# A change to a kernel

A Trainium2 kernel in Tile. Each change is traced through the code before it is run; then its result is given, and at the end why.

## The kernel

This version passes the check below. Parts that the changes do not touch are left out, as marked.

~~~python
import math
from contextlib import ExitStack
import concourse.bass as bass
import concourse.tile as tile
from concourse import mybir
from concourse._compat import with_exitstack
F32 = mybir.dt.float32
I32 = mybir.dt.int32
AF = mybir.ActivationFunctionType
ALU = mybir.AluOpType
AX = mybir.AxisListType
PSUM = bass.MemoryType.PSUM
DRAM = bass.MemoryType.DRAM
# ... lines 14 to 21 stand in the diff
NB = 3
CH = 512
EPS = 1e-5
def _rows(ap, n, width):
    return bass.AP(tensor=ap.tensor, offset=ap.offset, ap=[[0, n], [1, width]])
@with_exitstack
def gnn_mix_moe_kernel(ctx: ExitStack, tc: tile.TileContext, a: dict, out: bass.AP):
    nc = tc.nc
    N = a["x"].shape[0]
    T = a["src_t"].shape[1]
# ... lines 32 to 38 stand in the diff
        return min(CH, N - c * CH)
# ... lines 40 to 94 stand in the diff
            nc.scalar.dma_start(t_, src)
            return t_
        w_g1 = load("w_g1", [P, 2, 2 * MUL], a["W_g1"].rearrange("(k p) f -> p k f", p=P))
        w_g2 = load("w_g2", [P, 2, 2 * MUL], a["W_g2"].rearrange("(k p) f -> p k f", p=P))
        b_g1 = load("b_g1", [P, 2], a["b_g1"])
        b_g2 = load("b_g2", [P, 2], a["b_g2"])
# ... lines 101 to 105 left out
        b_nd0 = load("b_nd0", [P, MUL], _rows(a["b_nd0"], P, MUL))
        w_s1 = load("w_s1", [P, 2, HID], a["W_s1"][0 : 2 * MUL, :].rearrange("(k p) f -> p k f", p=P))
        w_v = load("w_v", [P, 4, D], a["W_v"].rearrange("(k p) f -> p k f", p=P))
        w_out = load("w_out", [P, 4, D], a["W_out"].rearrange("(k p) f -> p k f", p=P))
        b_add = load("b_add", [P, D], _rows(a["b_out"], P, D))
# ... lines 111 to 119 left out
        for s, name in enumerate(("W_qT", "W_kT")):
            wt = load(name, [P, 4, D], a[name].rearrange("(k p) f -> p k f", p=P), work, "wide")
            wr = w.tile([P, 4, NH * FD], F32, name=f"w_r{s}")
            for k2 in range(2):
                ps = psum.tile([P, 2, NH * FD], F32, name="ps_r", tag="mm")
                for kk in range(2):
                    kb = 2 * k2 + kk
                    for hp in range(4):
                        nc.tensor.matmul(
                            ps[:, kk, hp * 2 * FD : (hp + 1) * 2 * FD],
                            wt[:, hp, kb * P : (kb + 1) * P], r2, start=True, stop=True,
                        )
                nc.vector.tensor_copy(wr[:, 2 * k2 : 2 * k2 + 2, :], ps)
# ... lines 133 to 167 stand in the diff
            cols = slice(c * CH, c * CH + m)
            sq = work.tile([P, 3, CH], F32, name="sq", tag="wide")
# ... lines 170 to 176 stand in the diff
            hT = work.tile([P, 2, CH], F32, name="hT", tag="pair")
            for f in range(2):
                ps = psum.tile([P, CH], F32, name="ps_g1", tag="mm")
                nc.tensor.matmul(ps[:, :m], w_g1[:, 0, f * P : (f + 1) * P], xT[:, 0, cols], start=True, stop=False)
                nc.tensor.matmul(ps[:, :m], w_g1[:, 1, f * P : (f + 1) * P], n1[:, cols], start=False, stop=True)
                with tc.issue_after(rooted.ins):
                    nc.scalar.activation(hT[:, f, :m], ps[:, :m], AF.Silu, bias=b_g1[:, f : f + 1])
            xg = work.tile([P, 4, CH], F32, name="xg", tag="wide")
            for f in range(2):
                ps = psum.tile([P, CH], F32, name="ps_g2", tag="mm")
                for k in range(2):
                    nc.tensor.matmul(
                        ps[:, :m], w_g2[:, k, f * P : (f + 1) * P], hT[:, k, :m], start=(k == 0), stop=(k == 1)
                    )
                if f == 0:
                    nc.vector.tensor_scalar(xg[:, 0, :m], ps[:, :m], b_g2[:, 0:1], None, op0=ALU.add)
# ... lines 193 to 197 left out
            ps = psum.tile([P, CH], F32, name="ps_p0", tag="mm")
# ... lines 199 to 201 left out
            for t in tiles_of(c):
# ... lines 203 to 205 left out
                ps = psum.tile([P, HID + 3 * MUL], F32, name="ps_p1", tag="mm")
                nc.tensor.matmul(ps[:n, :HID], p0[:, lo : lo + n], w_s1p, start=True, stop=True)
                for b in range(3):
                    nc.tensor.matmul(
                        ps[:n, HID + b * P : HID + (b + 1) * P], xT[:, 1 + b, t * P : t * P + n], w_pre1,
                        start=True, stop=True,
                    )
                nc.scalar.copy(r[:n, : HID + 3 * MUL], ps[:n])
                ps = psum.tile([P, D], F32, name="ps_nd", tag="mm")
                for b in range(4):
                    nc.tensor.matmul(
                        ps[:n, b * P : (b + 1) * P], xg[:, b, lo : lo + n], w_nd0 if b == 0 else w_nd1,
                        start=True, stop=True,
                    )
                x0 = HID + 3 * MUL
                nc.vector.tensor_add(r[:n, x0 : x0 + MUL], ps[:n, :MUL], b_nd0[:n])
                nc.scalar.copy(r[:n, x0 + MUL :], ps[:n, MUL:])
# ... lines 223 to 229 stand in the diff
            mapped = nc.scalar.activation(e, e, AF.Exp)
            nc.vector.scalar_tensor_tensor(dst, ps, 0.0, e, op0=ALU.max, op1=ALU.add)
            return mapped
        GH = 4
        KVW = GH * HD + GH
        ps_kv = [psum_z.tile([P, GH * HD + 1], F32, name=f"ps_kv{g}") for g in range(2)]
        for t in range(NT):
            n = tn(t)
            rows = slice(t * P, t * P + n)
            ps_k = psum.tile([P, NH * FD], F32, name="ps_k", tag="mm")
            for k in range(4):
                nc.tensor.matmul(ps_k[:n], xT[:, k, rows], w_rk[:, k, :], start=(k == 0), stop=(k == 3))
            ps_v = psum.tile([P, D], F32, name="ps_v", tag="mm")
            for k in range(4):
                nc.tensor.matmul(ps_v[:n], xT[:, k, rows], w_v[:, k, :], start=(k == 0), stop=(k == 3))
# ... lines 245 to 262 left out
        for c in range(NCH):
            m = cn(c)
            cols = slice(c * CH, c * CH + m)
            qf = work.tile([P, 2, CH], F32, name="qf", tag="pair")
            for g in range(2):
                ps = psum.tile([P, CH], F32, name="ps_q", tag="mm")
                for k in range(4):
                    nc.tensor.matmul(
                        ps[:, :m], w_rq[:, k, g * P : (g + 1) * P], xT[:, k, cols], start=(k == 0), stop=(k == 3)
                    )
                mapped = feature_map(qf[:, g, :m], ps[:, :m], P, m)
            for t in tiles_of(c):
                n = tn(t)
                lo = t * P - c * CH
                ps = psum_z.tile([P, 2, 512], F32, name="ps_z")
                for g in range(2):
                    nc.tensor.matmul(ps[:n, g, :KVW], qf[:, g, lo : lo + n], kv[:, g, :], start=True, stop=True)
                rn = work.tile([P, 2, GH, 1], F32, name="rn")
                nc.vector.tensor_scalar(rn[:n, :, :, 0], ps[:n, :, GH * HD : KVW], 1e-6, None, op0=ALU.add)
                nc.vector.reciprocal(rn[:n], rn[:n])
                z = work.tile([P, 2, GH, HD], F32, name="z", tag="one")
                nc.vector.tensor_mul(
# ... lines 285 to 290 stand in the diff
                    nc.tensor.transpose(pt[:, b, :n], zf[:n, b * P : (b + 1) * P], ident[:n, :n])
                zT = work.tile([P, 4, P], F32, name="zT")
                nc.scalar.copy(zT[:, :, :n], pt[:, :, :n])
# ... lines 294 to 426 stand in the diff
        w_o0 = w.tile([P, MUL], F32, name="w_o0")
        nc.scalar.dma_start(w_o0, a["W_o0"])
        w_o1 = w.tile([P, MUL], F32, name="w_o1")
        nc.scalar.dma_start(w_o1, a["W_o1"])
        last = [(c + 2) * P - 1 for c in range(3)]
        w_gate = w.tile([P, 3, NE], F32, name="w_gate")
        for c in range(3):
            nc.scalar.dma_start(w_gate[:, c, :], _rows(a["Wg"][last[c] : last[c] + 1, :], P, NE))
        b_gate = w.tile([P, NE], F32, name="b_gate")
        nc.scalar.dma_start(b_gate, _rows(a["bg"], P, NE))
        b_h = w.tile([P, NE * NL * 4], F32, name="b_h")
# ... lines 438 to 463 stand in the diff
        xs = dram.tile([N, D], F32, name="xs")
        mv = w.tile([P, NT, 2], F32, name="mv3")
        nc.vector.memset(mv, 1.0)
        rs = w.tile([P, NT], F32, name="rs3")
        f3 = w.tile([P, NT, 3], F32, name="f3")
# ... lines 469 to 481 stand in the diff
                for b in range(4):
# ... lines 483 to 489 stand in the diff
            nc.scalar.activation(rs, mv[:, :, 1], AF.Sqrt, bias=eps)
            nc.vector.reciprocal(rs, rs)
            for c in range(3):
                nc.vector.tensor_sub(f3[:, :, c], base[:, :, last[c]], mv[:, :, 0])
                nc.vector.tensor_mul(f3[:, :, c], f3[:, :, c], rs)
            def over_e(v):
                return v.unsqueeze(2).to_broadcast([P, NT, NE])
            def over_t(v):
                return v.unsqueeze(1).to_broadcast([P, NT, NE])
# ... lines 499 to 505 left out
            def first_largest(g, k):
                top = w.tile([P, NT], F32, name=f"top{k}")
                nc.vector.tensor_reduce(top, g, AX.X, ALU.max)
                hot = w.tile([P, NT, NE], F32, name=f"hot{k}")
                nc.vector.tensor_tensor(hot, g, over_e(top), op=ALU.is_equal)
                nc.vector.tensor_mul(hot, hot, over_t(order))
                at = w.tile([P, NT], F32, name=f"at{k}")
# ... lines 513 to 526 left out
            ps_c = psum.tile([P, NT, NE], F32, name="ps_c", tag="mm")
            nc.tensor.matmul(ps_c, after, both, start=True, stop=True)
            ps_n = psum.tile([P, NT, NE], F32, name="ps_n", tag="mm")
# ... lines 530 to 538 left out
            held = w.tile([P, NE, NT], F32, name="held")
            nc.vector.tensor_copy(held, ps_n.rearrange("p t e -> p e t"))
            upto = w.tile([P, NE, NT], F32, name="upto")
# ... lines 542 to 548 left out
            tiles = w.tile([P, NE], F32, name="tiles")
            nc.vector.tensor_reduce(tiles, more, AX.X, ALU.add)
            first = w.tile([P, NE], F32, name="first")
# ... lines 552 to 559 left out
            slot = w.tile([P, 2, NT], F32, name="slot")
# ... lines 561 to 563 left out
            slot_i = w.tile([P, 2, NT], I32, name="slot_i")
            nc.vector.tensor_copy(slot_i, slot)
            at_i = w.tile([P, 2, NT], I32, name="at_i")
# ... lines 567 to 571 left out
            begun = w.tile([P, NS, NE], F32, name="begun")
# ... lines 573 to 581 left out
            same = w.tile([P, NS], F32, name="same")
# ... lines 583 to 595 left out
            for k in range(2):
                for t0 in range(0, NT, 5):
                    ts = slice(t0, t0 + 5)
# ... lines 599 to 618 left out
            share = w.tile([P, NS], F32, name="share")
            nc.vector.tensor_copy(share, ps_i[:, 1, :])
            of = w.tile([P, NS], F32, name="of")
            nc.vector.tensor_scalar(of, ps_i[:, 0, :], -1.0, 0.0, op0=ALU.add, op1=ALU.max)
            in_at = w.tile([P, NS], I32, name="in_at")
            nc.vector.tensor_copy(in_at, of)
            none = w.tile([P, NS], F32, name="none")
            nc.vector.tensor_scalar(none, ps_i[:, 0, :], 0.0, float(2 * NT * P), op0=ALU.is_equal, op1=ALU.mult)
            nc.vector.tensor_add(none, none, of)
            out_at = w.tile([P, NS], I32, name="out_at")
            nc.vector.tensor_copy(out_at, none)
# ... lines 630 to 636 stand in the diff
            nc.vector.tensor_mul(part, hot2, over_e(pr[:, 1, :]))
            nc.vector.tensor_add(mask, mask, part)
            for t in range(NT):
                n = tn(t)
                pm = psum.tile([NE, P], F32, name="ps_m", tag="mm")
                nc.tensor.matmul(pm[:, :n], mask[:n, t, :], ident[:n, :n], start=True, stop=True)
                mT = work.tile([NE, P], F32, name="mT")
                nc.scalar.copy(mT[:, :n], pm[:, :n])
                pb = psum.tile([P, D], F32, name="ps_b", tag="mm")
                nc.tensor.matmul(pb[:n], mT[:, :n], b_o, start=True, stop=True)
                nc.vector.tensor_add(base[:n, t, :], base[:n, t, :], pb[:n])
                nc.scalar.dma_start(out[t * P : t * P + n, :], base[:n, t, :])
        hp = c3.enter_context(tc.tile_pool(name="hp", bufs=3))
        def gather(dst, src, at, j, bound):
            nc.gpsimd.indirect_dma_start(
                out=dst, out_offset=None, in_=src,
                in_offset=bass.IndirectOffsetOnAxis(ap=at[:, j : j + 1], axis=0),
# ... lines 654 to 663 left out
        def transposed(xg):
            ps = psum_y.tile([P, 4, P], F32, name="ps_x", tag="x")
# ... lines 666 to 676 left out
        for j in range(NS):
# ... lines 678 to 683 left out
            bias = hp.tile([P, NL * 4], F32, name="bias")
# ... lines 685 to 688 left out
            for l in range(NL):
                pss = [psum.tile([P, P], F32, name=f"ps_f{f}", tag="mm") for f in range(4)]
# ... lines 691 to 695 left out
                h2 = hp.tile([P, 4, P], F32, name="h")
# ... lines 697 to 730 left out
def _lay_out(inputs):
# ... lines 732 to 736 left out
    E = i["src"].shape[0]
    T = -(-E // (P * G)) * G
# ... lines 739 to 751 left out
        "src_t": by_tile(i["src"]),
        "dst_t": by_tile(i["dst"]),
        "src_row": padded(i["src"]),
        "sh_t": by_tile(i["edge_attr_4"]),
# ... lines 756 to 793 left out
~~~

## The check

Each version is built for the chip and then run in the instruction-level simulator with its race detector on. The run must end, and the outputs must be finite and agree with the reference within bounds. A version can fail by a data race, a semaphore race, a deadlock, NaN or inf, wrong values, a read of memory that it has not written, or a refusal by the build. The simulator fills memory that was never written with NaN and refuses most reads of bytes that still belong to an earlier tile. Tile gives a tile its slot at its first write; tiles of one tag take their slots in the order in which the code first writes them, while other ready work may be reordered; a deadlock over slots is found when the kernel is built.

## Change 1, to the kernel above

~~~diff
--- before.py
+++ after.py
@@ -14,8 +14,10 @@
 P = 128
 D = 512
 MUL = 128
+PR = 2
 G = 4
-NACC = 2
+REC = 40
+CT = 28
 HID = 32
 NH, HD, FD = 8, 64, 32
 NE, NL = 8, 3
@@ -32,7 +34,8 @@
     NT = (N + P - 1) // P
     NCH = (N + CH - 1) // CH
     NS = (2 * N - NE) // P + NE
-    NPAD = (N + P + P - 1) // P * P
+    NPR = (T * P - NT) // (PR * P) + NT
+    NQ = (NPR * PR + G - 1) // G
     def tn(t):
         return min(P, N - t * P)
     def cn(c):
@@ -40,55 +43,170 @@
     def tiles_of(c):
         return range(c * CH // P, c * CH // P + (cn(c) + P - 1) // P)
     const = ctx.enter_context(tc.tile_pool(name="const", bufs=1))
-    keep = ctx.enter_context(tc.tile_pool(name="keep", bufs=1))
     dram = ctx.enter_context(tc.tile_pool(name="dram", bufs=1, space=DRAM))
-    base = keep.tile([P, NT, D], F32, name="base")
-    nc.vector.memset(base[:, NT - 1, :], 0.0)
-    for t in range(NT):
-        nc.sync.dma_start(base[: tn(t), t, :], a["x"][t * P : t * P + tn(t), :])
     jp = const.tile([P, P], I32, name="jp")
     nc.gpsimd.iota(jp, pattern=[[1, P]], base=0, channel_multiplier=-1)
     ident = const.tile([P, P], F32, name="ident")
     nc.vector.tensor_scalar(ident, jp, 0.0, None, op0=ALU.is_equal)
-    before = const.tile([P, P], F32, name="before")
-    nc.vector.tensor_scalar(before, jp, 0.0, None, op0=ALU.is_lt)
+    after = const.tile([P, P], F32, name="after")
+    nc.vector.tensor_scalar(after, jp, 0.0, None, op0=ALU.is_gt)
+    ones = const.tile([P, P], F32, name="ones")
+    nc.vector.memset(ones, 1.0)
     eps = const.tile([P, 1], F32, name="eps")
     nc.vector.memset(eps, EPS)
     half = const.tile([P, 1], F32, name="half")
     nc.vector.memset(half, 0.5)
+    pair_tile = const.tile([P, NPR], I32, name="pair_tile")
     rows_d = dram.tile([N, HID + 3 * MUL], F32, name="rows_d")
     rows_s = dram.tile([N, 3 * MUL + D], F32, name="rows_s")
-    acc = [dram.tile([NPAD, D], F32, name=f"acc{k}") for k in range(NACC)]
+    recs = dram.tile([NQ * G * P, REC], F32, name="recs")
     w_rows = [dram.tile([NE * P, 4 * D], F32, name=f"w_rows{l}") for l in range(NL + 1)]
-    def layer_norm_stats(pool):
-        mv = pool.tile([P, NT, 2], F32, name="mv")
-        nc.vector.memset(mv, 1.0)
-        for t in range(NT):
-            n = tn(t)
-            st = pool.tile([P, 6], F32, name="bn", bufs=3)
-            nc.vector.bn_stats(st[:n], base[:n, t, :])
-            nc.vector.bn_aggr(mv[:n, t, :], st[:n])
-        rs = pool.tile([P, NT], F32, name="rs")
-        nc.scalar.activation(rs, mv[:, :, 1], AF.Sqrt, bias=eps)
-        nc.vector.reciprocal(rs, rs)
-        return mv, rs
-    def normalise(dst, t, mv, rs):
-        n = tn(t)
+    def counted(pool, name, pattern, shape, base=0, channel=0):
+        i_ = pool.tile(shape, I32, name=f"{name}_i")
+        nc.gpsimd.iota(i_, pattern=pattern, base=base, channel_multiplier=channel)
+        f_ = pool.tile(shape, F32, name=name)
+        nc.vector.tensor_copy(f_, i_)
+        return f_
+    def waits_for(ins, other):
+        tc.add_manual_dep(
+            ins.ins, other.ins.name,
+            mybir.DependencyInfo(mybir.DependencyClass.Sync, mybir.DependencyReason.DATA),
+            reason="rows at places known on the chip alone",
+        )
+    lane = counted(const, "lane", [[1, P]], [P, P])
+    with ExitStack() as c1:
+        srt = c1.enter_context(tc.tile_pool(name="srt", bufs=1))
+        chk = c1.enter_context(tc.tile_pool(name="chk", bufs=2))
+        w = c1.enter_context(tc.tile_pool(name="w1", bufs=1))
+        psum = c1.enter_context(tc.tile_pool(name="psum1", bufs=4, space=PSUM))
+        c0 = c1.enter_context(ExitStack())
+        psum_h = c0.enter_context(tc.tile_pool(name="psum_h", bufs=2, space=PSUM))
+        tmp = c0.enter_context(tc.tile_pool(name="tmp", bufs=1))
+        to_i = srt.tile([P, T], I32, name="to_i")
+        nc.sync.dma_start(to_i, a["src_t"])
+        of_i = srt.tile([P, T], I32, name="of_i")
+        nc.sync.dma_start(of_i, a["dst_t"])
+        w_f1 = srt.tile([P, HID], F32, name="w_f1")
+        for r in range(4):
+            nc.sync.dma_start(w_f1[r * HID : (r + 1) * HID, :], a["W_f1"])
+        sh = srt.tile([P, T, 4], F32, name="sh")
+        nc.sync.dma_start(sh, a["sh_t"])
+        zw = NQ * G * REC // 10
+        zero = tmp.tile([P, zw], F32, name="zero")
+        nc.vector.memset(zero, 0.0)
+        flat = recs.rearrange("s f -> (s f)")
+        cleared = [
+            nc.gpsimd.dma_start(
+                flat[k * P * zw : (k + 1) * P * zw].rearrange("(p f) -> p f", p=P), zero
+            )
+            for k in range(10)
+        ]
+        in_tile_i = tmp.tile([P, T], I32, name="in_tile_i")
+        nc.vector.tensor_single_scalar(in_tile_i, to_i, 7, op=ALU.arith_shift_right)
+        in_tile = tmp.tile([P, T], F32, name="in_tile")
+        nc.vector.tensor_copy(in_tile, in_tile_i)
+        to_f = tmp.tile([P, T], F32, name="to_f")
+        nc.vector.tensor_copy(to_f, to_i)
+        local = srt.tile([P, T], F32, name="local")
+        nc.vector.scalar_tensor_tensor(local, in_tile, -float(P), to_f, op0=ALU.mult, op1=ALU.add)
+        one_t = tmp.tile([P, T], F32, name="one_t")
+        nc.vector.memset(one_t, 1.0)
+        hot = tmp.tile([P, NT, T], F32, name="hot")
+        upto = tmp.tile([P, NT, T], F32, name="upto")
+        for b in range(NT):
+            nc.vector.tensor_scalar(hot[:, b, :], in_tile, float(b), None, op0=ALU.is_equal)
+            nc.vector.tensor_tensor_scan(
+                upto[:, b, :], one_t, hot[:, b, :], 0.0, op0=ALU.mult, op1=ALU.add
+            )
+        sums = tmp.tile([P, NT], F32, name="sums")
+        nc.vector.tensor_copy(sums, upto[:, :, T - 1])
+        ps_c = psum.tile([P, NT], F32, name="ps_c", tag="mm")
+        nc.tensor.matmul(ps_c, after, sums, start=True, stop=True)
+        ps_n = psum.tile([P, NT], F32, name="ps_n", tag="mm")
+        nc.tensor.matmul(ps_n, ones, sums, start=True, stop=True)
+        many_i = tmp.tile([P, NT], I32, name="many_i")
+        nc.vector.tensor_scalar(many_i, ps_n, float(PR * P - 1), None, op0=ALU.add)
+        nc.vector.tensor_single_scalar(many_i, many_i, 8, op=ALU.arith_shift_right)
+        many = tmp.tile([P, NT], F32, name="many")
+        nc.vector.tensor_copy(many, many_i)
+        first = srt.tile([P, NT], F32, name="first")
+        nc.vector.tensor_tensor_scan(first, one_t[:, :NT], many, 0.0, op0=ALU.mult, op1=ALU.add)
+        nc.vector.tensor_sub(first, first, many)
+        from_ = tmp.tile([P, NT], F32, name="from_")
+        nc.vector.scalar_tensor_tensor(from_, first, float(PR * P), ps_c, op0=ALU.mult, op1=ALU.add)
+        nc.vector.tensor_single_scalar(from_, from_, -1.0, op=ALU.add)
+        for b in range(NT):
+            nc.vector.scalar_tensor_tensor(
+                upto[:, b, :], upto[:, b, :], from_[:, b : b + 1], hot[:, b, :], op0=ALU.add, op1=ALU.mult
+            )
+        slot = tmp.tile([P, T], F32, name="slot")
+        nc.vector.tensor_reduce(slot, upto.rearrange("p b t -> p t b"), AX.X, ALU.add)
+        slot_i = tmp.tile([P, T], I32, name="slot_i")
+        nc.vector.tensor_copy(slot_i, slot)
+        at_i = srt.tile([P, T], I32, name="at_i")
         nc.vector.tensor_scalar(
-            dst[:n], base[:n, t, :], mv[:n, t, 0:1], rs[:n, t : t + 1],
-            op0=ALU.subtract, op1=ALU.mult,
+            at_i, slot_i, P - 1, 2, op0=ALU.bitwise_and, op1=ALU.logical_shift_left
         )
-    def transpose_rows(dst, src, t, psum):
-        n = tn(t)
-        ps = psum.tile([P, 4, P], F32, name="ps_t", tag="mm")
-        for b in range(4):
-            nc.tensor.transpose(ps[:, b, :n], src[:n, b * P : (b + 1) * P], ident[:n, :n])
-        nc.scalar.copy(dst[:, :, t * P : t * P + n], ps[:, :, :n])
-    with ExitStack() as c1:
-        w = c1.enter_context(tc.tile_pool(name="w1", bufs=1))
+        which = tmp.tile([P, T], I32, name="which")
+        nc.vector.tensor_scalar(
+            which, slot_i, 7, G - 1, op0=ALU.arith_shift_right, op1=ALU.bitwise_and
+        )
+        nc.vector.tensor_tensor(at_i, at_i, which, op=ALU.bitwise_or)
+        nc.vector.tensor_single_scalar(which, slot_i, -G * P, op=ALU.bitwise_and)
+        nc.vector.tensor_tensor(at_i, at_i, which, op=ALU.bitwise_or)
+        placed = []
+        fresh = None
+        for c in range(T // CT):
+            ts = slice(c * CT, (c + 1) * CT)
+            ea = chk.tile([P, CT // 4 * P], F32, name="ea")
+            for r in range(4):
+                e0 = (c * CT + r * (CT // 4)) * P
+                nc.sync.dma_start(
+                    ea[r * HID : (r + 1) * HID, :], a["edge_attr"][:, e0 : e0 + CT // 4 * P]
+                )
+            rec = chk.tile([P, CT, REC], F32, name="rec")
+            reci = rec.bitcast(I32)
+            nc.vector.tensor_copy(rec[:, :, 0:4], sh[:, ts, :])
+            nc.vector.tensor_copy(reci[:, :, 4], of_i[:, ts])
+            nc.vector.tensor_copy(reci[:, :, 5], to_i[:, ts])
+            nc.vector.tensor_copy(rec[:, :, 6], local[:, ts])
+            nc.vector.memset(rec[:, :, 7], 0.0)
+            for h in range(2):
+                ps = psum_h.tile([P, 2, 512], F32, name="ps_h1")
+                for i in range(CT // 4):
+                    for r in range(2):
+                        rows = slice((2 * h + r) * HID, (2 * h + r + 1) * HID)
+                        nc.tensor.matmul(
+                            ps[:, r, i * HID : (i + 1) * HID], ea[rows, i * P : (i + 1) * P], w_f1[rows, :],
+                            start=True, stop=True,
+                        )
+                cw = CT // 4 * HID
+                sp = chk.tile([P, 2, cw], F32, name="sp1")
+                nc.scalar.activation(sp, ps[:, :, :cw], AF.Abs)
+                nc.scalar.activation(sp, sp, AF.Exp, scale=-1.0)
+                fresh = nc.scalar.activation(sp, sp, AF.Ln, bias=half, scale=0.5)
+                for r in range(2):
+                    i0 = (2 * h + r) * (CT // 4)
+                    nc.vector.scalar_tensor_tensor(
+                        rec[:, i0 : i0 + CT // 4, 8:], ps[:, r, :cw].rearrange("p (i f) -> p i f", f=HID), 0.0,
+                        sp[:, r, :].rearrange("p (i f) -> p i f", f=HID), op0=ALU.max, op1=ALU.add,
+                    )
+            for i in range(CT):
+                t = c * CT + i
+                put = nc.gpsimd.indirect_dma_start(
+                    out=recs[:, :], out_offset=bass.IndirectOffsetOnAxis(ap=at_i[:, t : t + 1], axis=0),
+                    in_=rec[:, i, :], in_offset=None,
+                )
+                placed.append(put)
+        for put in placed:
+            for z in cleared:
+                waits_for(put, z)
+            tc.declare_no_dep(put.ins, group="put", reason="edges have places of their own")
+            tc.add_to_no_dep_group("put", put.ins)
+        c0.close()
+        lnp = c1.enter_context(tc.tile_pool(name="lnp", bufs=4))
         big = c1.enter_context(tc.tile_pool(name="big1", bufs=1))
         work = c1.enter_context(tc.tile_pool(name="work1", bufs=2))
-        psum = c1.enter_context(tc.tile_pool(name="psum1", bufs=4, space=PSUM))
         psum_z = c1.enter_context(tc.tile_pool(name="psum_z", bufs=1, space=PSUM))
         def load(name, shape, src, pool=w, tag=None):
             t_ = pool.tile(shape, F32, name=name, tag=tag or name)
@@ -133,35 +251,35 @@
             w_r.append(wr)
         w_rq, w_rk = w_r
         xT = big.tile([P, 4, N], F32, name="xT")
-        mv, rs = layer_norm_stats(w)
         for t in range(NT):
             n = tn(t)
+            rows = slice(t * P, t * P + n)
+            x = lnp.tile([P, D], F32, name="x")
+            nc.sync.dma_start(x[:n], a["x"][rows, :])
+            st = lnp.tile([P, 6], F32, name="bn")
+            nc.vector.bn_stats(st[:n], x[:n])
+            mv = lnp.tile([P, 2], F32, name="mv")
+            nc.vector.bn_aggr(mv[:n], st[:n])
+            rs = lnp.tile([P, 1], F32, name="rs")
+            nc.scalar.activation(rs[:n], mv[:n, 1:2], AF.Ln, bias=eps[:n])
+            fresh = nc.scalar.activation(rs[:n], rs[:n], AF.Exp, scale=-0.5)
             xn = work.tile([P, D], F32, name="xn")
-            normalise(xn, t, mv, rs)
-            added = nc.gpsimd.tensor_add(base[:n, t, :], base[:n, t, :], b_add[:n])
-            nc.vector.tensor_add(base[:n, t, :], base[:n, t, :], xn[:n])
-            transpose_rows(xT, xn, t, psum)
-        zero = w.tile([P, 2 * D], F32, name="zero")
-        nc.gpsimd.memset(zero, 0.0)
-        with tc.issue_after(added.ins):
-            for k in range(NACC):
-                r0 = N if k == 0 else 0
-                while r0 < NPAD:
-                    left = NPAD - r0
-                    n, r = (min(2 * P, left), 2) if left % 2 == 0 else (1, 1)
-                    nc.gpsimd.dma_start(
-                        acc[k][r0 : r0 + n, :].rearrange("(p r) d -> p (r d)", r=r),
-                        zero[: n // r, : r * D],
-                    )
-                    r0 += n
-        with tc.issue_after(added.ins):
-            for e in range(NE):
-                for l in range(NL + 1):
-                    src = a["Wh"][e, l] if l < NL else a["Wo"][e]
-                    nc.gpsimd.dma_start(
-                        w_rows[l][e * P : (e + 1) * P, :].rearrange("p (k f) -> p k f", k=4),
-                        src.rearrange("(k p) f -> p k f", p=P),
-                    )
+            nc.vector.tensor_scalar(
+                xn[:n], x[:n], mv[:n, 0:1], rs[:n], op0=ALU.subtract, op1=ALU.mult
+            )
+            nc.vector.tensor_add(x[:n], x[:n], xn[:n])
+            nc.sync.dma_start(out[rows, :], x[:n])
+            ps = psum.tile([P, 4, P], F32, name="ps_t", tag="mm")
+            for b in range(4):
+                nc.tensor.transpose(ps[:, b, :n], xn[:n, b * P : (b + 1) * P], ident[:n, :n])
+            nc.scalar.copy(xT[:, :, rows], ps[:, :, :n])
+        for e in range(NE):
+            for l in range(NL + 1):
+                src = a["Wh"][e, l] if l < NL else a["Wo"][e]
+                nc.sync.dma_start(
+                    w_rows[l][e * P : (e + 1) * P, :].rearrange("p (k f) -> p k f", k=4),
+                    src.rearrange("(k p) f -> p k f", p=P),
+                )
         n1 = big.tile([P, N], F32, name="n1")
         for c in range(NCH):
             m = cn(c)
@@ -170,7 +288,8 @@
             nc.vector.tensor_mul(sq[:, :, :m], xT[:, 1:4, cols], xT[:, 1:4, cols])
             nc.vector.tensor_add(sq[:, 0, :m], sq[:, 0, :m], sq[:, 1, :m])
             nc.vector.tensor_add(sq[:, 0, :m], sq[:, 0, :m], sq[:, 2, :m])
-            rooted = nc.scalar.activation(n1[:, cols], sq[:, 0, :m], AF.Sqrt, scale=1.0 / 3.0)
+            with tc.issue_after(fresh.ins):
+                rooted = nc.scalar.activation(n1[:, cols], sq[:, 0, :m], AF.Sqrt, scale=1.0 / 3.0)
         for c in range(NCH):
             m = cn(c)
             cols = slice(c * CH, c * CH + m)
@@ -223,7 +342,18 @@
                 rows = slice(t * P, t * P + n)
                 nc.sync.dma_start(rows_d[rows, :], r[:n, : HID + 3 * MUL])
                 nc.sync.dma_start(rows_s[rows, :], r[:n, HID:])
-                nc.sync.dma_start(acc[0][rows, :], r[:n, x0:])
+        pair_no = counted(srt, "pair_no", [[1, NPR]], [P, NPR])
+        pair_f = srt.tile([P, NPR], F32, name="pair_f")
+        for k0 in range(0, NPR, 44):
+            ks = slice(k0, min(NPR, k0 + 44))
+            k = ks.stop - k0
+            begun = srt.tile([P, 44, NT], F32, name="begun")
+            nc.vector.tensor_tensor(
+                begun[:, :k, :], pair_no[:, ks].unsqueeze(2).to_broadcast([P, k, NT]),
+                first.unsqueeze(1).to_broadcast([P, k, NT]), op=ALU.is_ge,
+            )
+            nc.vector.tensor_reduce(pair_f[:, ks], begun[:, :k, :], AX.X, ALU.add)
+        nc.vector.tensor_scalar(pair_tile, pair_f, -1.0, None, op0=ALU.add)
         def feature_map(dst, ps, n, m):
             e = work.tile([P, CH], F32, name="fm")[:n, :m]
             nc.vector.tensor_scalar(e, ps, 0.0, None, op0=ALU.min)
@@ -285,6 +415,10 @@
                     z[:n], ps[:n, :, : GH * HD].rearrange("p g (h f) -> p g h f", h=GH),
                     rn[:n].to_broadcast([n, 2, GH, HD]),
                 )
+                rows = slice(t * P, t * P + n)
+                y = lnp.tile([P, D], F32, name="y", bufs=2)
+                nc.sync.dma_start(y[:n], out[rows, :])
+                nc.vector.tensor_add(y[:n], y[:n], b_add[:n])
                 pt = psum.tile([P, 4, P], F32, name="ps_zt", tag="mm")
                 zf = z.rearrange("p g h f -> p (g h f)")
                 for b in range(4):
@@ -294,133 +428,211 @@
                 po = psum.tile([P, D], F32, name="ps_o", tag="mm")
                 for k in range(4):
                     nc.tensor.matmul(po[:n], zT[:, k, :n], w_out[:, k, :], start=(k == 0), stop=(k == 3))
-                nc.vector.tensor_add(base[:n, t, :], base[:n, t, :], po[:n])
+                nc.vector.tensor_add(y[:n], y[:n], po[:n])
+                nc.sync.dma_start(out[rows, :], y[:n])
+    keep = ctx.enter_context(tc.tile_pool(name="keep", bufs=1))
+    acc = keep.tile([P, NT, D], F32, name="acc")
     with ExitStack() as c2:
         w = c2.enter_context(tc.tile_pool(name="w2", bufs=1))
-        gat = c2.enter_context(tc.tile_pool(name="gat", bufs=3))
+        gat = c2.enter_context(tc.tile_pool(name="gat", bufs=4))
         work = c2.enter_context(tc.tile_pool(name="work2", bufs=2))
-        ps1 = c2.enter_context(tc.tile_pool(name="ps1", bufs=1, space=PSUM))
-        ps2 = c2.enter_context(tc.tile_pool(name="ps2", bufs=2, space=PSUM))
-        to_i = w.tile([P, T], I32, name="to_i")
-        nc.sync.dma_start(to_i, a["src_t"])
-        of_i = w.tile([P, T], I32, name="of_i")
-        nc.sync.dma_start(of_i, a["dst_t"])
-        sh = w.tile([P, T, 4], F32, name="sh")
-        nc.sync.dma_start(sh, a["sh_t"])
-        w_f1 = w.tile([HID, HID], F32, name="w_f1")
-        nc.scalar.dma_start(w_f1, a["W_f1"])
+        ps_a = c2.enter_context(tc.tile_pool(name="ps_a", bufs=1, space=PSUM))
+        ps_w = c2.enter_context(tc.tile_pool(name="ps_w", bufs=1, space=PSUM))
+        ps_o = c2.enter_context(tc.tile_pool(name="ps_o", bufs=2, space=PSUM))
         w_s1c = w.tile([P, HID], F32, name="w_s1c")
         nc.scalar.dma_start(w_s1c, a["W_s1"][2 * MUL :, :])
-        w_fs = w.tile([2 * HID, D], F32, name="w_fs")
-        nc.scalar.dma_start(w_fs[:HID], a["W_f2"])
-        nc.scalar.dma_start(w_fs[HID:], a["W_s2"])
-        to_f = w.tile([P, T], F32, name="to_f")
-        nc.vector.tensor_copy(to_f, to_i)
-        spare_i = w.tile([P, 1], I32, name="spare_i")
-        nc.gpsimd.iota(spare_i, pattern=[[0, 1]], base=N, channel_multiplier=1)
-        spare = w.tile([P, 1], F32, name="spare")
-        nc.vector.tensor_copy(spare, spare_i)
-        away = w.tile([P, T], F32, name="away")
-        nc.vector.tensor_scalar(away, to_f, spare, -1.0, op0=ALU.subtract, op1=ALU.mult)
+        nc.vector.tensor_single_scalar(w_s1c, w_s1c, 1.0 / 3.0, op=ALU.mult)
+        w_f2 = w.tile([P, D], F32, name="w_f2")
+        w_s2 = w.tile([P, D], F32, name="w_s2")
+        for r in range(4):
+            nc.scalar.dma_start(w_f2[r * HID : (r + 1) * HID, :], a["W_f2"])
+            nc.scalar.dma_start(w_s2[r * HID : (r + 1) * HID, :], a["W_s2"])
+        nc.vector.tensor_single_scalar(w_f2[:, 3 * MUL :], w_f2[:, 3 * MUL :], 1.0 / math.sqrt(3.0), op=ALU.mult)
+        nc.vector.memset(acc, 0.0)
         with tc.issue_after(mapped.ins):
             table = nc.scalar.preload_act_table_set("natural_log_exp_and_others")
-        isq3 = 1.0 / math.sqrt(3.0)
-        for g in range(T // G):
-            gs = slice(g * G, (g + 1) * G)
-            gd = gat.tile([P, G, HID + 3 * MUL], F32, name="gd")
-            gx = gat.tile([P, G, 3 * MUL + D], F32, name="gx")
-            for i in range(G):
-                t = g * G + i
+        class Quad:
+            pass
+        quads = [Quad() for _ in range(NQ)]
+        def fetch(q, k):
+            Q = quads[q]
+            if k == 0:
+                Q.rec = gat.tile([P, G, REC], F32, name="rec2", bufs=6)
+                loaded = nc.sync.dma_start(
+                    Q.rec, recs[q * G * P : (q + 1) * G * P, :].rearrange("(p i) f -> p i f", i=G)
+                )
+                if q == 0:
+                    for put in placed:
+                        waits_for(loaded, put)
+                Q.gd = gat.tile([P, G, HID + 3 * MUL], F32, name="gd", bufs=3)
+                Q.gx = gat.tile([P, G, 3 * MUL + D], F32, name="gx", bufs=5)
+            reci = Q.rec.bitcast(I32)
+            for i in (2 * k, 2 * k + 1):
                 nc.gpsimd.indirect_dma_start(
-                    out=gd[:, i, :], out_offset=None, in_=rows_d[:, :],
-                    in_offset=bass.IndirectOffsetOnAxis(ap=to_i[:, t : t + 1], axis=0),
+                    out=Q.gd[:, (i + 2) % G, :], out_offset=None, in_=rows_d[:, :],
+                    in_offset=bass.IndirectOffsetOnAxis(ap=reci[:, i, 5:6], axis=0),
                 )
                 nc.gpsimd.indirect_dma_start(
-                    out=gx[:, i, :], out_offset=None, in_=rows_s[:, :],
-                    in_offset=bass.IndirectOffsetOnAxis(ap=of_i[:, t : t + 1], axis=0),
-                )
-            row = gat.tile([P, G, P], I32, name="row")
-            nc.sync.dma_start(row.rearrange("p g j -> p (g j)"), _rows(a["src_row"][g * G * P :], P, G * P))
-            ea = gat.tile([HID, G * P], F32, name="ea")
-            nc.sync.dma_start(ea, a["edge_attr"][:, g * G * P : (g + 1) * G * P])
-            sel = work.tile([P, G, P], F32, name="sel")
-            nc.vector.tensor_tensor(
-                sel, row, to_f[:, gs].unsqueeze(2).to_broadcast([P, G, P]), op=ALU.is_equal
-            )
-            dup = work.tile([P, G, P], F32, name="dup")
-            nc.vector.tensor_mul(dup, sel, before.unsqueeze(1).to_broadcast([P, G, P]))
-            cnt = work.tile([P, G], F32, name="cnt")
-            nc.vector.tensor_reduce(cnt, dup, AX.X, ALU.add)
-            nc.vector.scalar_tensor_tensor(cnt, cnt, 0.0, away[:, gs], op0=ALU.is_gt, op1=ALU.mult)
-            at = work.tile([P, G], I32, name="at", bufs=3)
-            nc.vector.tensor_add(at, cnt, to_f[:, gs])
-            prod = work.tile([P, G, 3 * MUL], F32, name="prod")
-            nc.vector.tensor_mul(prod, gd[:, :, HID:], gx[:, :, : 3 * MUL])
-            ps_ip = ps1.tile([P, G * P], F32, name="ps_ip")
+                    out=Q.gx[:, i, :], out_offset=None, in_=rows_s[:, :],
+                    in_offset=bass.IndirectOffsetOnAxis(ap=reci[:, i, 4:5], axis=0),
+                )
+        def products(q):
+            Q = quads[q]
+            Q.prod = work.tile([P, G, 3 * MUL], F32, name="prod")
+            for k in range(2):
+                g = slice(2 * k, 2 * k + 2)
+                nc.gpsimd.tensor_mul(
+                    Q.prod[:, g, :], Q.gd[:, g, HID:], Q.gx[:, 2 - 2 * k : 4 - 2 * k, : 3 * MUL]
+                )
+        def turn(q):
+            Q = quads[q]
+            ps = ps_a.tile([P, G, P], F32, name="ps_ip")
             for i in range(G):
                 for b in range(3):
                     nc.tensor.matmul(
-                        ps_ip[:, i * P : (i + 1) * P], prod[:, i, b * P : (b + 1) * P], ident,
+                        ps[:, i, :], Q.prod[:, i, b * P : (b + 1) * P], ident, is_transpose=True,
                         start=(b == 0), stop=(b == 2),
                     )
-            ip = work.tile([P, G * P], F32, name="ip")
-            nc.scalar.activation(ip, ps_ip, AF.Copy, scale=1.0 / 3.0)
-            ps_h = ps1.tile([2 * HID, G * P], F32, name="ps_h")
-            nc.tensor.matmul(ps_h[:HID], w_f1, ea, start=True, stop=True)
+            Q.ip = work.tile([P, G, P], F32, name="ip")
+            nc.scalar.copy(Q.ip, ps)
+        def hidden(q):
+            Q = quads[q]
+            Q.ps = ps_a.tile([P, 3, P], F32, name="ps_h")
+            ps = Q.ps[:, 2, :].rearrange("p (i f) -> p i f", f=HID)
             for i in range(G):
-                es = slice(i * P, (i + 1) * P)
-                nc.tensor.matmul(ps_h[HID:, es], gd[:, i, :HID], ident, start=True, stop=False)
-                nc.tensor.matmul(ps_h[HID:, es], w_s1c, ip[:, es], start=False, stop=True)
-            sp = work.tile([2 * HID, G * P], F32, name="sp")
-            nc.scalar.activation(sp, ps_h, AF.Abs)
+                nc.tensor.matmul(ps[:, i, :], Q.ip[:, i, :], w_s1c, start=True, stop=True)
+            Q.h1 = work.tile([P, G, HID], F32, name="h1")
+            nc.vector.tensor_copy(Q.h1, Q.rec[:, :, 8:])
+            Q.h = work.tile([P, G, HID], F32, name="h2")
+            nc.vector.tensor_add(Q.h, ps, Q.gd[:, :, :HID])
+        def softplus(q):
+            Q = quads[q]
+            sp = work.tile([P, G, HID], F32, name="sp")
+            nc.scalar.activation(sp, Q.h, AF.Abs)
             with tc.issue_after(table.ins):
                 nc.scalar.activation(sp, sp, AF.Exp, scale=-1.0)
-            nc.scalar.activation(sp, sp, AF.Ln, bias=half[: 2 * HID], scale=0.5)
-            hid = work.tile([2 * HID, G * P], F32, name="hid")
-            nc.vector.scalar_tensor_tensor(hid, ps_h, 0.0, sp, op0=ALU.max, op1=ALU.add)
-            for i in range(G):
-                t = g * G + i
-                es = slice(i * P, (i + 1) * P)
-                wa = ps2.tile([P, D], F32, name="wa")
-                nc.tensor.matmul(wa, hid[:HID, es], w_fs[:HID], start=True, stop=True)
-                wb = ps2.tile([P, D], F32, name="wb")
-                nc.tensor.matmul(wb, hid[HID:, es], w_fs[HID:], start=True, stop=True)
-                wt = work.tile([P, D], F32, name="wt")
-                nc.scalar.activation(wt[:, : 2 * MUL], wa[:, : 2 * MUL], AF.Copy, scale=sh[:, t, 0:1])
-                nc.scalar.copy(wt[:, 2 * MUL :], wa[:, 2 * MUL :])
-                nc.vector.tensor_mul(wt, wt, wb)
-                w1, w3, w2, w4 = (wt[:, k * MUL : (k + 1) * MUL] for k in range(4))
-                x0, xa, xb, xc = (gx[:, i, (3 + k) * MUL : (4 + k) * MUL] for k in range(4))
-                dot = work.tile([P, MUL], F32, name="dot")
-                nc.scalar.activation(dot, xa, AF.Copy, scale=sh[:, t, 1:2])
-                nc.vector.scalar_tensor_tensor(dot, xb, sh[:, t, 2:3], dot, op0=ALU.mult, op1=ALU.add)
-                nc.vector.scalar_tensor_tensor(dot, xc, sh[:, t, 3:4], dot, op0=ALU.mult, op1=ALU.add)
-                nc.vector.scalar_tensor_tensor(dot, dot, isq3, w4, op0=ALU.mult, op1=ALU.mult)
-                ft = work.tile([P, 4, MUL], F32, name="ft")
-                nc.vector.tensor_mul(ft[:, 0, :], w1, x0)
-                nc.vector.tensor_add(ft[:, 0, :], ft[:, 0, :], dot)
-                nc.vector.tensor_mul(w2, w2, x0)
-                nc.vector.tensor_mul(
-                    ft[:, 1:4, :], gx[:, i, 4 * MUL :].rearrange("p (b u) -> p b u", b=3),
-                    w3.unsqueeze(1).to_broadcast([P, 3, MUL]),
-                )
-                for b in range(1, 4):
+            nc.scalar.activation(sp, sp, AF.Ln, bias=half, scale=0.5)
+            nc.vector.scalar_tensor_tensor(Q.h, Q.h, 0.0, sp, op0=ALU.max, op1=ALU.add)
+        def turn_hidden(q):
+            Q = quads[q]
+            nc.tensor.transpose(Q.ps[:, 0, :], Q.h1.rearrange("p i f -> p (i f)"), ident)
+            nc.tensor.transpose(Q.ps[:, 1, :], Q.h.rearrange("p i f -> p (i f)"), ident)
+            Q.hT = work.tile([P, 2, P], F32, name="hT")
+            nc.scalar.copy(Q.hT, Q.ps[:, :2, :])
+        pairs = [Quad() for _ in range(NPR)]
+        def parts(s):
+            return quads[s // 2], (s % 2 * 2, s % 2 * 2 + 1)
+        def weigh(s):
+            Q, tiles = parts(s)
+            R = pairs[s]
+            wa = ps_w.tile([P, PR, D], F32, name="wa")
+            wb = ps_w.tile([P, PR, D], F32, name="wb")
+            for k, i in enumerate(tiles):
+                r = slice(i * HID, (i + 1) * HID)
+                nc.tensor.matmul(wa[:, k, :], Q.hT[r, 0, :], w_f2[r, :], start=True, stop=True)
+            for k, i in enumerate(tiles):
+                i = (i + 2) % G
+                r = slice(i * HID, (i + 1) * HID)
+                nc.tensor.matmul(wb[:, k, :], Q.hT[r, 1, :], w_s2[r, :], start=True, stop=True)
+            R.wt = work.tile([P, PR, D], F32, name="wt")
+            for k, i in enumerate(tiles):
+                nc.scalar.activation(
+                    R.wt[:, k, : 2 * MUL], wa[:, k, : 2 * MUL], AF.Copy, scale=Q.rec[:, i, 0:1]
+                )
+            nc.scalar.copy(R.wt[:, :, 2 * MUL :], wa[:, :, 2 * MUL :])
+            nc.vector.tensor_mul(R.wt, R.wt, wb)
+        def dots(s):
+            Q, tiles = parts(s)
+            R = pairs[s]
+            R.dot = work.tile([P, PR, MUL], F32, name="dot")
+            x = Q.gx[:, :, 3 * MUL :]
+            for k, i in enumerate(tiles):
+                nc.scalar.activation(R.dot[:, k, :], x[:, i, MUL : 2 * MUL], AF.Copy, scale=Q.rec[:, i, 1:2])
+        def dots2(s):
+            Q, tiles = parts(s)
+            R = pairs[s]
+            x = Q.gx[:, :, 3 * MUL :]
+            for c in (2, 3):
+                for k, i in enumerate(tiles):
                     nc.vector.scalar_tensor_tensor(
-                        ft[:, b, :], w2, sh[:, t, b : b + 1], ft[:, b, :], op0=ALU.mult, op1=ALU.add
-                    )
-                ps_s = ps2.tile([P, D], F32, name="ps_s")
-                nc.tensor.matmul(ps_s, sel[:, i, :], ft.rearrange("p b u -> p (b u)"), start=True, stop=True)
-                so = work.tile([P, D], F32, name="so", bufs=6)
-                nc.scalar.copy(so, ps_s)
-                nc.gpsimd.indirect_dma_start(
-                    out=acc[i % NACC][:, :], out_offset=bass.IndirectOffsetOnAxis(ap=at[:, i : i + 1], axis=0),
-                    in_=so, in_offset=None, compute_op=ALU.add,
-                )
+                        R.dot[:, k, :], x[:, i, c * MUL : (c + 1) * MUL], Q.rec[:, i, c : c + 1], R.dot[:, k, :],
+                        op0=ALU.mult, op1=ALU.add,
+                    )
+        def which(s):
+            Q, tiles = parts(s)
+            R = pairs[s]
+            R.one = work.tile([P, PR, P], F32, name="one")
+            nc.vector.tensor_tensor(
+                R.one, lane.unsqueeze(1).to_broadcast([P, PR, P]),
+                Q.rec[:, tiles[0] : tiles[1] + 1, 6:7].to_broadcast([P, PR, P]), op=ALU.is_equal,
+            )
+        def feats(s):
+            Q, tiles = parts(s)
+            R = pairs[s]
+            ts = slice(tiles[0], tiles[1] + 1)
+            R.ft = work.tile([P, PR, 2, D], F32, name="ft")
+            R.au = work.tile([P, PR, MUL], F32, name="au")
+            x = Q.gx[:, ts, 3 * MUL :]
+            w1, w3, w2, w4 = (R.wt[:, :, k * MUL : (k + 1) * MUL] for k in range(4))
+            nc.vector.tensor_mul(R.au, w2, x[:, :, :MUL])
+            for k, i in enumerate(tiles):
+                for c in range(1, 4):
+                    nc.scalar.activation(
+                        R.ft[:, k, 1, c * MUL : (c + 1) * MUL], R.au[:, k, :], AF.Copy, scale=Q.rec[:, i, c : c + 1]
+                    )
+            nc.vector.tensor_mul(R.ft[:, :, 0, :MUL], w1, x[:, :, :MUL])
+            nc.vector.tensor_mul(
+                R.ft[:, :, 0, MUL:].rearrange("p k (b u) -> p k b u", b=3),
+                x[:, :, MUL:].rearrange("p k (b u) -> p k b u", b=3),
+                w3.unsqueeze(2).to_broadcast([P, PR, 3, MUL]),
+            )
+            nc.vector.tensor_mul(R.ft[:, :, 1, :MUL], w4, R.dot)
+        def gather_up(s):
+            R = pairs[s]
+            ps = ps_o.tile([P, D], F32, name="ps_s")
+            for k in range(PR):
+                for m in range(2):
+                    nc.tensor.matmul(
+                        ps, R.one[:, k, :], R.ft[:, k, m, :], start=(k == 0 and m == 0), stop=(k == 1 and m == 1)
+                    )
+            b = nc.vector.value_load(pair_tile[0:1, s : s + 1], min_val=0, max_val=NT - 1)
+            sums = acc[:, bass.ds(b, 1), :].rearrange("p t f -> p (t f)")
+            nc.vector.tensor_add(sums, sums, ps)
+        with tc.manual_schedule(
+            engines={mybir.EngineType.PE, mybir.EngineType.Activation, mybir.EngineType.DVE, mybir.EngineType.Pool}
+        ):
+            LEAD = 9
+            for s in range(-LEAD, NPR):
+                def due(ahead):
+                    q, r = divmod(s + ahead, PR)
+                    return [q] if r == 0 and 0 <= q < NQ else []
+                if s + LEAD < NPR:
+                    fetch((s + LEAD) // PR, (s + LEAD) % PR)
+                for q in due(6):
+                    products(q)
+                if 0 <= s + 1 < NPR:
+                    dots(s + 1)
+                    which(s + 1)
+                    weigh(s + 1)
+                for q in due(2):
+                    turn_hidden(q)
+                for q in due(3):
+                    softplus(q)
+                for q in due(5):
+                    turn(q)
+                if 0 <= s + 1 < NPR:
+                    dots2(s + 1)
+                    feats(s + 1)
+                if s >= 0:
+                    gather_up(s)
+                for q in due(4):
+                    hidden(q)
     with ExitStack() as c3:
         wts = c3.enter_context(tc.tile_pool(name="wts", bufs=1))
         w = c3.enter_context(tc.tile_pool(name="w3", bufs=1))
         psum = c3.enter_context(tc.tile_pool(name="psum3", bufs=6, space=PSUM))
         psum_y = c3.enter_context(tc.tile_pool(name="psum_y", bufs=1, space=PSUM))
+        base = acc
         w_set = [
             [wts.tile([P, 4, D], F32, name=f"we{b}_{l}") for l in range(NL + 1)] for b in range(NB)
         ]
@@ -438,26 +650,15 @@
         nc.scalar.dma_start(b_h, a["bh"])
         b_o = w.tile([NE, D], F32, name="b_o")
         nc.scalar.dma_start(b_o, a["bo"])
-        def counted(name, pattern, shape, base=0, channel=0):
-            i_ = w.tile(shape, I32, name=f"{name}_i")
-            nc.gpsimd.iota(i_, pattern=pattern, base=base, channel_multiplier=channel)
-            f_ = w.tile(shape, F32, name=name)
-            nc.vector.tensor_copy(f_, i_)
-            return f_
-        after = w.tile([P, P], F32, name="after")
-        nc.vector.tensor_scalar(after, jp, 0.0, None, op0=ALU.is_gt)
-        ones = w.tile([P, P], F32, name="ones")
-        nc.vector.memset(ones, 1.0)
-        tok = counted("tok", [[P, NT]], [P, NT], channel=1)
+        tok = counted(w, "tok", [[P, NT]], [P, NT], channel=1)
         valid = w.tile([P, NT], F32, name="valid")
         nc.vector.tensor_scalar(valid, tok, float(N), None, op0=ALU.is_lt)
         tok1 = w.tile([P, NT], F32, name="tok1")
         nc.vector.scalar_tensor_tensor(tok1, tok, 1.0, valid, op0=ALU.add, op1=ALU.mult)
-        order = counted("order", [[-1, NE]], [P, NE], base=NE)
-        each = counted("each", [[1, NS]], [P, NS])
-        lane = counted("lane", [[1, P]], [P, P])
-        row = counted("row", [[0, 1]], [P, 1], channel=1)
-        fills = counted("fills", [[0, NE], [P, NT]], [P, NE, NT])
+        order = counted(w, "order", [[-1, NE]], [P, NE], base=NE)
+        each = counted(w, "each", [[1, NS]], [P, NS])
+        row = counted(w, "row", [[0, 1]], [P, 1], channel=1)
+        fills = counted(w, "fills", [[0, NE], [P, NT]], [P, NE, NT])
         firsts = w.tile([P, NE, NT], F32, name="firsts")
         nc.vector.memset(firsts, 1.0)
         nc.vector.memset(firsts[:, :, 0:1], 0.0)
@@ -469,13 +670,16 @@
         with tc.tile_pool(name="work3", bufs=2) as work:
             for t in range(NT):
                 n = tn(t)
-                ac = work.tile([P, NACC, D], F32, name="ac", bufs=3)
-                for k in range(NACC):
-                    nc.sync.dma_start(ac[:n, k, :], acc[k][t * P : t * P + n, :])
-                nc.vector.tensor_add(ac[:n, 0, :], ac[:n, 0, :], ac[:n, 1, :])
+                own = work.tile([P, 2, D], F32, name="own", bufs=2)
+                nc.sync.dma_start(own[:n, 0, :], rows_s[t * P : t * P + n, 3 * MUL :])
+                nc.sync.dma_start(own[:n, 1, :], out[t * P : t * P + n, :])
                 pt = psum.tile([P, 4, P], F32, name="ps_at", tag="mm")
                 for b in range(4):
-                    nc.tensor.transpose(pt[:, b, :n], ac[:n, 0, b * P : (b + 1) * P], ident[:n, :n])
+                    fs = slice(b * P, (b + 1) * P)
+                    for k, src in enumerate((acc[:n, t, fs], own[:n, 0, fs])):
+                        nc.tensor.matmul(
+                            pt[:, b, :n], src, ident[:n, :n], is_transpose=True, start=(k == 0), stop=(k == 1)
+                        )
                 oT = work.tile([P, 4, P], F32, name="oT")
                 nc.scalar.copy(oT[:, :, :n], pt[:, :, :n])
                 po = psum.tile([P, D], F32, name="ps_lo", tag="mm")
@@ -483,7 +687,7 @@
                     nc.tensor.matmul(
                         po[:n, b * P : (b + 1) * P], oT[:, b, :n], w_o0 if b == 0 else w_o1, start=True, stop=True
                     )
-                nc.vector.tensor_add(base[:n, t, :], base[:n, t, :], po[:n])
+                nc.vector.tensor_add(base[:n, t, :], own[:n, 1, :], po[:n])
                 st = work.tile([P, 6], F32, name="bn3", bufs=3)
                 nc.vector.bn_stats(st[:n], base[:n, t, :])
                 nc.vector.bn_aggr(mv[:n, t, :], st[:n])
@@ -630,7 +834,9 @@
             for t in range(NT):
                 n = tn(t)
                 xn = work.tile([P, D], F32, name="xn3", bufs=3)
-                normalise(xn, t, mv, rs)
+                nc.vector.tensor_scalar(
+                    xn[:n], base[:n, t, :], mv[:n, t, 0:1], rs[:n, t : t + 1], op0=ALU.subtract, op1=ALU.mult
+                )
                 nc.sync.dma_start(xs[t * P : t * P + n, :], xn[:n])
             mask = w.tile([P, NT, NE], F32, name="mask")
             nc.vector.tensor_mul(mask, hot1, over_e(pr[:, 0, :]))
~~~

### Trace

1. Hunks in order.
   - Constants: PR, REC=40, CT=28. NPAD and NACC go; NPR and NQ come.
   - Setup: `base` and `before` go; `after`, `ones`, `lane`, `pair_tile` and DRAM `recs` come.
   - Sort block: pools srt, chk, w1, psum1 (4 banks), psum_h and tmp; 10 clears, then T scatters into `recs`.
   - Layer norm: per tile in lnp; the residual goes to `out`; w_rows copies move to sync.
   - n1: `issue_after(fresh.ins)`.
   - `pair_tile`; then the attention tail reads and rewrites `out`.
   - Edge phase: software pipeline over quads and pairs; `acc` is in SBUF.
   - Phase 3: `base = acc`, `own`, accumulating transposes, explicit normalise.

2. Record size. `zw = NQ * G * REC // 10` is 16·NQ. Ten clears of 128·16·NQ give 20480·NQ elements, and `recs` holds NQ·512·40 = 20480·NQ. The clear is exact.

3. Sort arithmetic. `after` is 1 where column > row, so ps_c counts earlier partitions. `many_i` is (count+255)>>8. Slot is first·256 + ps_c − 1 + inclusive scan, so the first edge gets 0. The place is (slot&127)<<2 | (slot>>7)&3 | slot&−512. For slot 300 that is p=44, i=2, q=0, row 178. The load view `"(p i) f -> p i f"` reads row 44·4+2 = 178. Each place is unique.

4. Does NPR cover all pairs? The sum of ceil(n/256) over NT tiles is at most (T·128−NT)//256+NT, which is the code's formula. Spare records are zeros: sh=0 and local=0, so they add nothing, and index 0 is a valid row.

5. PSUM in the first phase: psum1 has 4 banks, psum_h 2×2 banks, 8 in all. c0 closes before psum_z is opened (ps_z two banks, two ps_kv). Two row groups never share a bank: r picks both the row group and the bank of `ps[:, r, ...]`, and the next h uses the other buffer. On reuse the readers of the old tile come first. Starts at partitions 0/32/64/96 are legal for these operands of 32 partitions.

6. Are record bytes all written? Fields 0:4, 4, 5, 6, 7 and 8: are filled for all 28 tiles; i0 runs 0, 7, 14, 21. The matmuls fill 224 columns per bank and `:cw` reads 224.

7. Scatter ordering. Every put waits on every clear through `waits_for(put, z)`. Puts are exempt from one another, and their places are distinct. For loads, q=0 waits on all puts. Later rec2 loads are first written in code order on the same sync queue, behind a sequencer that has already waited, so they also follow the puts.

8. `out` as scratch: `nc.sync.dma_start(out[rows, :], x[:n])`, later `nc.sync.dma_start(y[:n], out[rows, :])`, written again, then read into `own`. The same queue does not order a DMA that reads bytes after the earlier DMA that writes them; the Trainium skill says such a dependent DMA needs the earlier completion semaphore. No manual dependency is given here, so safety rests on the tracking of RAW accesses covering a kernel argument. The printed lines do not show otherwise; this remains a risk.

9. Layer norm: exp(−0.5·ln(var+eps)) equals 1/sqrt. Slices are :n throughout. The sum x + xn + b_add + po equals the old base.

10. Half swap in the quad: tile i goes to gd slot (i+2)%4. products pairs gd 0:2 with gx 2:4 and gd 2:4 with gx 0:2. prod, ip and h follow the gd index. `weigh` reads hT row block (i+2)%G for wb and i for wa. For pair 0, wa uses row groups 0 and 1, wb 2 and 3, in four different banks. The Trainium skill warns of row tiles sharing a bank; none do here at once.

11. PSUM in the edge phase: ps_ip 1, ps_h 1, wa 2, wb 2, ps_s 2×1, 8 banks. SBUF there: gd 19968, gx 71680, rec2 3840, work2 about 52 KB, weights about 4 KB, plus 2048·NT for acc. N is left out; NT=20 gives about 195 KB of about 208 KiB, which fits.

12. Slot turnover in manual order. Quad q is fetched at s=2q−9 and 2q−8, products run at 2q−6, turn 2q−5, hidden 2q−4, softplus 2q−3, turn_hidden 2q−2, weigh 2q−1 and 2q.
   - gd (3): last read 2q−4; quad q+3 is fetched at 2q−3.
   - gx (5): last read by feats at s=2q; q+5 at 2q+1.
   - rec2 (6): q+6 at 2q+3.
   - ps_h (1): turn_hidden(q) at 2q−2 comes before hidden(q+1) at the end of that trip.
   - one and ft (2): pair s+1 is made before gather_up(s); two are live.
   Every release is emitted before the reuse, so no cycle closes.

13. First trips: s=−9 fetches (0,0), s=−8 (0,1), s=−6 products(0), s=−2 turn_hidden(0), s=−1 weigh(0), s=0 gather_up(0). Consistent.

14. Last trip: if NPR is odd, is the last quad half fetched? `if s + LEAD < NPR` then skips k=1, leaving gd 0:2 and gx 2:4 unwritten, while products reads all four. T is a multiple of 28, so (T·128−NT)//256 = T/2−1 and T/2 is even. NPR is odd exactly when NT is even. N is not printed, so this is a real conditional fault: an even NT would give a read of an earlier tile's bytes.

15. Feature algebra: columns are w1, w3, w2, w4. sh0 scales the first two blocks, 1/√3 is folded into the w4 columns of w_f2, and 1/3 into w_s1c. ft row 0 holds w1·x0 and w3·x; row 1 holds w4·dot and sh·w2·x0. All 512 columns of both are written. The four matmuls into ps_s form one group in one bank.

16. Accumulating transposes: `is_transpose=True` with start only on the first. The Trainium skill says 1- and 2-byte transposes never accumulate; these are fp32, and it says an fp32 transpose sets the bit. Each region finishes its group before the next start clears the bank's bits.

17. Operands: products on gpsimd touch SBUF only; each DVE instruction has one PSUM input. acc is zeroed first, and the dynamic adds are all on DVE. In phase 3, rows_s columns 384: equal the old acc[0] seed, and `lane`, `after`, `ones` live in const. `mv` and `rs` there are the w3 tiles.

18. Weighing: slots, banks, layout and algebra all close. The riskiest access is the re-read of `out`, resting on tracked RAW dependencies; the other doubt is the half quad at odd NPR, met as a read of stale tile bytes. Neither is shown to occur by the printed lines. The forecast is a pass, with the half quad the likeliest failure.

Verdict before the run: it passes the check (chance of passing: 64 in 100).

### Result

The version passed the check. It also gave the right result on a Trainium2 chip.

## Why change 1 passed

A near version deadlocked:

~~~text
DeadlockException: Deadlock detected!
Tile rec2_5190 (needed by I-5191, InstDMACopy from kernel.py::461) is waiting for a slot of tag 'rec2' (without tag= or offset=, a tile's tag is its name) of pool 'gat' (bufs=6); all of that tag's slots are held by rec2_4714, rec2_4742, rec2_4770, rec2_4825, rec2_4889, rec2_5032.
Tile ps_h_4871 (needed by I-4872, InstMatmult from kernel.py::503) is waiting for a slot of tag 'ps_h' (without tag= or offset=, a tile's tag is its name) of pool 'ps_a' (bufs=1); all of that tag's slots are held by ps_h_4816.
[cut]
~~~

From that version to this one:

~~~diff
--- before.py
+++ after.py
@@ -604,12 +604,10 @@
             LEAD = 9
             for s in range(-LEAD, NPR):
-                def at(k, ahead):
-                    q, r = divmod(s + ahead, 2)
-                    return q if r == k and 0 <= q < NQ and s + ahead >= 0 else None
-                f = s + LEAD
-                if 0 <= f < NPR:
-                    fetch(f // 2, f % 2)
-                q = at(1, 6)
-                if q is not None:
+                def due(ahead):
+                    q, r = divmod(s + ahead, PR)
+                    return [q] if r == 0 and 0 <= q < NQ else []
+                if s + LEAD < NPR:
+                    fetch((s + LEAD) // PR, (s + LEAD) % PR)
+                for q in due(6):
                     products(q)
                 if 0 <= s + 1 < NPR:
@@ -617,21 +615,17 @@
                     which(s + 1)
                     weigh(s + 1)
-                q = at(1, 5)
-                if q is not None:
+                for q in due(2):
+                    turn_hidden(q)
+                for q in due(3):
+                    softplus(q)
+                for q in due(5):
                     turn(q)
-                q = at(0, 4)
-                if q is not None:
-                    hidden(q)
-                q = at(1, 3)
-                if q is not None:
-                    softplus(q)
                 if 0 <= s + 1 < NPR:
                     dots2(s + 1)
                     feats(s + 1)
-                q = at(0, 2)
-                if q is not None:
-                    turn_hidden(q)
                 if s >= 0:
                     gather_up(s)
+                for q in due(4):
+                    hidden(q)
     with ExitStack() as c3:
         wts = c3.enter_context(tc.tile_pool(name="wts", bufs=1))
~~~

The likeliest place to break was the single `ps_h` slot in `ps_a` (bufs=1). `hidden(q)` opens that tile, and `turn_hidden(q)` later writes two more regions of it and copies it out, so the slot is freed only after that.

The near version ran `hidden` on `at(0, 4)`, s=2q−4, and `turn_hidden` on `at(0, 2)`, s=2q−2. One trip therefore held both `hidden(q+1)` and `turn_hidden(q)`, with `hidden` written first. PE is under `tc.manual_schedule`, so the `hidden(q+1)` matmul waited for a slot whose release needed PE transposes queued behind it. The message shows this: `ps_h_4871`, needed by I-4872 (InstMatmult), waits on `ps_h_4816`. Likely these are quads 1 and 0, in trip s=−2.

The `rec2` line is likely the consequence: fetching ran on until six records were held and no consumer advanced.

Here `for q in due(2): turn_hidden(q)` precedes `for q in due(4): hidden(q)`, now last in the trip, and `softplus` is due one trip earlier (2q−3). The two still share a trip, so only their order in the body protects the slot. The rule comes from the code (bufs=1, manual order) and the message.

The trace in hindsight. Step 12 decided it: it placed `turn_hidden(q)` at 2q−2 "before hidden(q+1) at the end of that trip", which is the part of the diff that removes the deadlock; the earlier trips for `products`, `turn` and `softplus` are not needed for that. The final weighing named the `out` re-read as riskiest instead.

The recounts hold, among them record 178, 20480·NQ, gx 71680 and eight banks.

Step 11's NT=20 is a guess. Step 14's "T is a multiple of 28" is not in the printed layout code, which rounds T to G=4, but its parity argument needs only that 4. Step 14's half quad needs an even NT, which would include that 20; the pass suggests that the tested NPR is even, and an odd NPR remains a fault in the printed code. Step 8's doubt over `out` raised no race in the detector, and the chip run also gave the right result.

To carry over. When a software pipeline is written under a manual engine order, check for each one-slot tag that, within a trip, the last use of the old tile is written before the first write of the next.
